# A change to a kernel

A Trainium2 kernel in raw Bass. Each change is traced through the code before it is run; then its result is given, and at the end why.

## The inputs

From the reference program:

~~~python
kernel_name = 'mk_vit_tower_d2_tok_img768_r4_ec25e6'
~~~

The reference program's inputs, by name, type and shape:

~~~text
x: float32 [16, 3, 96, 96]
L0_tok_ln1_g: float32 [768]
L0_tok_ln1_b: float32 [768]
L0_tok_W: float32 [768, 192]
L0_tok_b: float32 [192]
L0_tok_ln2_g: float32 [192]
L0_tok_ln2_b: float32 [192]
L0_tok_cls_token: float32 [192]
L0_tok_pos_embed: float32 [1, 37, 192]
L0_attn_log_slope: float32 [12]
L0_attn_Wq: float32 [192, 192]
L0_attn_Wk: float32 [192, 192]
L0_attn_Wv: float32 [192, 192]
L0_attn_Wo: float32 [192, 192]
L0_attn_Wg1: float32 [192, 16]
L0_attn_Wg2: float32 [16, 192]
L0_attn_ln_w: float32 [192]
L0_attn_ln_b: float32 [192]
L0_ffn_norm1_w: float32 [192]
L0_ffn_w_qkv: float32 [192, 1152]
L0_ffn_w_out: float32 [768, 192]
L0_ffn_norm2_w: float32 [192]
L0_ffn_w_router: float32 [192, 16]
L0_ffn_w_gate_up: float32 [16, 192, 768]
L0_ffn_w_down: float32 [16, 384, 192]
L1_attn_w_qkv: float32 [576, 192]
L1_attn_g_qkv: float32 [192]
L1_attn_w_proj: float32 [192, 192]
L1_attn_g_proj: float32 [192]
L1_ffn_gate_weight: float32 [8, 192]
L1_ffn_gate_bias: float32 [8]
L1_ffn_w1: float32 [8, 128, 192]
L1_ffn_w2: float32 [8, 192, 128]
L1_ffn_w3: float32 [8, 128, 192]
L1_ffn_sw1: float32 [128, 192]
L1_ffn_sw2: float32 [192, 128]
L1_ffn_sw3: float32 [128, 192]
~~~

## The kernel

This version passes the check below. Parts that the changes do not touch are left out, as marked.

~~~python
from contextlib import ExitStack
import numpy as np
import concourse.bass as bass
from concourse import mybir
ALU = mybir.AluOpType
ACT = mybir.ActivationFunctionType
AX = mybir.AxisListType
F32 = mybir.dt.float32
BF16 = mybir.dt.bfloat16
U32 = mybir.dt.uint32
IMAGES = 16
PATCHES = 36
SEQ = PATCHES + 1
PER_TILE = 3
ROWS = PER_TILE * SEQ
TILES = -(-IMAGES // PER_TILE)
GROUP = 3
GROUPS = TILES // GROUP
COLS = GROUP * ROWS
# ... lines 20 to 26 left out
HEADS = 12
HD1 = E // HEADS
HD2 = 64
KV = 3
REP = HEADS // KV
# ... lines 32 to 35 left out
RING = 4
# ... lines 37 to 43 left out
CONST_PARTS = (("ident", 128), ("swap", 128), ("causal", ROWS), ("block", ROWS), ("ahead", ROWS),
# ... lines 45 to 72 left out
def vit_tower(nc, consts, patches, w_patch, ln1_gb, rows_e, pos_rows, cls_rows, slopes, wqk1, wv1, wo1, wg1, wg2,
              norm_cols, wqk2, wv2, wout2, wrouter0, w_gate_up, w_down, w_tern, g_tern, w_gate1, gate_bias,
              w13, w2, out):
    with ExitStack() as ctx:
        S = Semaphores(nc, ctx)
        def sb(name, shape, dt=F32):
            return ctx.enter_context(nc.sbuf_tensor(name, shape, dt))
# ... lines 80 to 104 left out
        ident = const("ident")
        ident_bf = sb("ident_bf", [128, 128], BF16)
        causal_bf = sb("causal_bf", [ROWS, ROWS], BF16)
# ... lines 108 to 153 left out
        PB = 3
        area_e = sb("area_e", [128, 2 * PB * HEADS * ROWS])
        p_buf = part(area_e, 0, ROWS, "s p n", s=PB, p=HEADS, n=ROWS)
        pt_buf = part(area_e, PB * HEADS * ROWS, ROWS, "s p n", s=PB, p=HEADS, n=ROWS)
# ... lines 158 to 173 left out
        qk2 = part(area_c, 0, 128, "m n", m=8, n=TILES * ROWS)
# ... lines 175 to 177 left out
        o2_t = patch_t
# ... lines 179 to 232 left out
        psum = [ctx.enter_context(nc.psum_tensor(f"slot{n}", [128, 2, 512], F32)) for n in range(RING)]
        def by_tile(slot, width=E, rows=ROWS):
            return slot[:].rearrange("p b (s x) -> p (b s) x", s=2)[0:rows, 0:GROUP, 0:width]
        def tile_cols(t):
            return slice(t * ROWS, (t + 1) * ROWS)
# ... lines 238 to 243 left out
        def on_tiles(ap, n=GROUP):
            return ap.unsqueeze(1).to_broadcast([ap.shape[0], n, ap.shape[1]])
        def along(ap, n):
            return ap.unsqueeze(2).to_broadcast([ap.shape[0], ap.shape[1], n])
        slot_of = {}
        ring = {"uses": 0, "freed": [[] for _ in range(RING)]}
        def take(pe, key, *freed_by):
            n = ring["uses"] % RING
            for s, value in ring["freed"][n]:
                pe.wait_ge(S[s], value)
            ring["freed"][n] = list(freed_by)
            ring["uses"] += 1
            slot_of[key] = psum[n]
            return psum[n]
# ... lines 258 to 269 left out
        def _(pe):
            mm, tr = nc.tensor.matmul, nc.tensor.transpose
            def rows_to_columns(src, g, key, ready, *freed_by):
                slot = take(pe, key, *freed_by)
                for i, t in enumerate(group_tiles(g)):
                    at = slice(i * ROWS, (i + 1) * ROWS)
                    tr(slot[:, 0, at], src[:, t, 0:128], ident[0:ROWS, 0:ROWS])
                    for half in range(2):
                        last = mm(slot[64 * half:64 * half + 64, 1, at], src[:, t, 128:E], ident[0:ROWS, 0:ROWS],
                                  start=True, stop=True)
                last.then_inc(S[ready], 1)
            def project_rows(lhs, w, g, key, ready, *freed_by):
                slot = take(pe, key, *freed_by)
                for i, t in enumerate(group_tiles(g)):
                    dst = by_tile(slot, w.shape[2])[:, i, :]
                    for c, rows in enumerate((128, E - 128)):
                        last = mm(dst, lhs[0:rows, c, tile_cols(t)], w[0:rows, c, :], start=(c == 0), stop=(c == 1))
                last.then_inc(S[ready], 1)
            def project_ints_rows(w, g, key, ready, *freed_by):
                slot = take(pe, key, *freed_by)
                for i, t in enumerate(group_tiles(g)):
                    for c in range(2):
                        last = mm(by_tile(slot, w.shape[2])[:, i, :], q_int_t[:, c, tile_cols(t)], w[:, c, :],
                                  start=(c == 0), stop=(c == 1))
                last.then_inc(S[ready], 1)
            def packed_pairs(pairs, columns):
                for outs, w in pairs:
                    for b in range(2):
                        mm(outs[b], w[:, b, :], columns[:, 0, :], start=True, stop=False, skip_group_check=True)
                for outs, w in pairs:
                    for b in range(2):
                        half = slice(64 * b, 64 * b + 64)
                        last = mm(outs[b], w[half, 2, :], columns[half, 1, :], start=False, stop=True,
                                  skip_group_check=True)
                return last
            pe.wait_ge(S["ident_loaded"], 16)
            for g in range(GROUPS):
                pe.wait_ge(S["patch_normed"], g + 1)
                for u in range(PCH // 2):
                    freed = ([("patch_t_dve", u + 1), ("patch_t_act", u + 1)] if g == 0
                             else [("patch_t_act", PCH // 2 + 2 * (u + 1))])
                    slot = take(pe, ("patch_t", g, u), *freed)
                    for b in range(2):
                        c = 2 * u + b
                        for i, t in enumerate(group_tiles(g)):
                            last = tr(slot[:, b, i * ROWS:(i + 1) * ROWS], patch_x[:, t, c * 128:(c + 1) * 128],
                                      ident[0:ROWS, 0:ROWS])
# ... lines 317 to 320 left out
                slot = take(pe, ("embed", g), ("embed_biased", g + 1))
                for i, t in enumerate(group_tiles(g)):
                    for c in range(PCH):
                        last = mm(by_tile(slot)[:, i, :], patch_t[:, c, tile_cols(t)], wp_sb[:, c, :],
# ... lines 325 to 328 left out
            for g in range(GROUPS):
# ... lines 330 to 333 left out
                for m in range(3):
                    slot = take(pe, ("qk1", g, m), ("qk1_silu", 3 * g + m + 1))
# ... lines 336 to 338 left out
                slot = take(pe, ("g1", g), ("g1_copied", g + 1))
                for c, rows in enumerate((128, 64)):
                    last = mm(slot[0:KH, 0, 0:COLS], wg1_sb[0:rows, c, :], x_t[0:rows, c, gcols(g)], start=(c == 0),
# ... lines 342 to 344 left out
                for u, parts in enumerate(((0, 1), (2,))):
                    slot = take(pe, ("gate1", g, u), ("gate1_tanh", 2 * g + u + 1))
                    for b, m in enumerate(parts):
                        last = mm(slot[:, b, 0:COLS], wg2_sb[:, m, :], g1_t[:, gcols(g)], start=True, stop=True)
                    last.then_inc(S["gate1_done"], 1)
            def energies(t):
                for jp in range(2):
                    slot = take(pe, ("energy", t, jp), ("energy_decayed", 2 * t + jp + 1))
                    for m in range(3):
                        for b in range(2):
                            r = 32 * (2 * jp + b)
                            last = mm(slot[0:ROWS, b, m * ROWS:(m + 1) * ROWS], qk1[r:r + 32, 1, m, tile_cols(t)],
                                      qk1[r:r + 32, 0, m, tile_cols(t)], start=True, stop=True)
                    last.then_inc(S["energy_done"], 1)
            def decay_values(t):
                slot = take(pe, ("decay_out", t), ("o1_gated", t + 1))
                pe.wait_ge(S["energy_decayed"], 2 * t + 2)
                for m in range(3):
                    for j in range(4):
                        at = t * E + (4 * m + j) * HD1
                        last = mm(slot[32 * j:32 * j + 32, 0, m * ROWS:(m + 1) * ROWS], v1_wide[:, at:at + 32],
                                  p_buf[:, t % PB, j * 3 + m, :], start=True, stop=True)
# ... lines 367 to 370 left out
            def keep_warm(times, bank=None):
                if bank is None:
                    n = ring["uses"] % RING
                    for s, value in ring["freed"][n]:
                        pe.wait_ge(S[s], value)
                    bank = psum[n][:, 0, :]
                for _ in range(times):
                    mm(bank, ident_bf[:], ident_bf[:].unsqueeze(1).to_broadcast([128, 4, 128]), start=True, stop=True)
            def project_out1(g):
                pe.wait_ge(S["o1_gated"], 3 * g + 3)
                slot = take(pe, ("attn1", g), ("attn1_normed", g + 1))
                for i, t in enumerate(group_tiles(g)):
                    for m in range(3):
                        last = mm(by_tile(slot)[:, i, :], o1_c[:, m, tile_cols(t)], wo1_sb[:, m, :],
                                  start=(m == 0), stop=(m == 2))
                last.then_inc(S["attn1_done"], 1)
            for t in range(TILES):
# ... lines 388 to 390 left out
                if t == GROUP + 2:
                    keep_warm(8, slot_of[("decay_out", t - 2)][:, 1, :])
                energies(t)
                if t:
                    decay_values(t - 1)
            keep_warm(20, slot_of[("decay_out", TILES - 2)][:, 1, :])
            decay_values(TILES - 1)
            pe.wait_ge(S["w_attn2_loaded"], 64)
            def project_qk2(g, u):
                n = 4 * g + u
                slot = take(pe, ("qk2", g, u), ("qk2_raw", n + 1))
                packed_pairs([((slot[:, 0, 0:COLS], slot[:, 1, 0:COLS]), wqk2_sb[:, u])],
                             x_t[:, :, gcols(g)]).then_inc(S["qk2_done"], 1)
            def swap_qk2(g, u):
                n = 4 * g + u
                pe.wait_ge(S["qk2_raw"], n + 1)
                slot = take(pe, ("swap", g, u), ("qk2_sin", n + 1))
                for b in range(2):
                    last = mm(slot[:, b, 0:COLS], const("swap"), raw[:, n % 2, b, :], start=True, stop=True)
                last.then_inc(S["qk2_swapped"], 1)
            for g in range(GROUPS):
                pe.wait_ge(S["x_normed"], 2 + g + 1)
                rows_to_columns(xn, g, ("x1_t", g), "x_turned", ("x_t_ready", 2 + g + 1))
                if g == 0:
                    project_out1(1)
                pe.wait_ge(S["x_t_ready"], 2 + g + 1)
                for u in range(4):
                    project_qk2(g, u)
                    if u:
                        swap_qk2(g, u - 1)
# ... lines 421 to 447 stand in the diff
                    last.then_inc(S["probs_turned"], 1)
# ... lines 449 to 455 stand in the diff
                        last = mm(slot[64 * half:64 * half + 64, b, 0:heads * ROWS], v2[:, t, kv, :],
                                  pt_buf[:, t % PB, first:first + heads, :], start=True, stop=True)
                last.then_inc(S["attended"], 1)
            def project_out2(g):
                pe.wait_ge(S["o2_t_ready"], 3 * g + 3)
                slot = take(pe, ("attn2", g), ("hh_ready", g + 1))
                for i, t in enumerate(group_tiles(g)):
                    for c in range(6):
                        last = mm(by_tile(slot)[:, i, :], o2_t[:, c, tile_cols(t)], wout2_sb[:, c, :],
                                  start=(c == 0), stop=(c == 5))
                last.then_inc(S["attn2_done"], 1)
# ... lines 467 to 483 stand in the diff
                rows_to_columns(hh, g, ("m_t", g), "x_turned", ("m_t_ready", g + 1))
# ... lines 485 to 492 stand in the diff
            project_out2(1)
            router_logits(0)
            turn_moe_rows(1)
            keep_warm(4)
            router_logits(1)
            def feed_up(n, w, columns):
                for part in range(2):
                    take(pe, ("ff", n, part), ("ff_silu" if part == 0 else "ff_hidden", n + 1))
                gate, up = slot_of[("ff", n, 0)], slot_of[("ff", n, 1)]
                for g in range(GROUPS):
                    for part, slot in enumerate((gate, up)):
                        mm(slot[:, g, 0:live_cols(g)], w[:, part, :], columns[:, 0, gcols(g, live_cols(g))],
                           start=True, stop=False, skip_group_check=True)
                for g in range(GROUPS):
                    for part, slot in enumerate((gate, up)):
                        half = slice(64 * part, 64 * part + 64)
                        last = mm(slot[:, g, 0:live_cols(g)], w[half, 2, :], columns[half, 1, gcols(g, live_cols(g))],
                                  start=False, stop=True, skip_group_check=True)
                last.then_inc(S["ff_up"], 2)
            def feed_down(n, down, pieces, hidden_after):
                for g in range(GROUPS):
                    slot = take(pe, ("down", n, g), ("ff_added", GROUPS * n + g + 1))
                    pe.wait_ge(S["ff_hidden"], hidden_after)
                    for i, t in enumerate(group_tiles(g)):
                        rows = min(ROWS, TOKENS - t * ROWS)
                        for c in range(pieces):
                            last = mm(by_tile(slot, rows=rows)[:, i, :], hid[:, n % 2, c, t * ROWS:t * ROWS + rows],
                                      down[:, c, :], start=(c == 0), stop=(c == pieces - 1))
                    last.then_inc(S["ff_down"], 1)
            keep_warm(9)
            pe.wait_ge(S["hot_ready"], 1)
            slot = take(pe, "ranks", ("ranks_used", 1))
            mm(slot[0:ROWS, 0, 0:(TILES + 1) * EXPERTS0], before_bf[0:ROWS, 0:ROWS], hot_bf[:], start=True, stop=False)
            for t in range(TILES):
                rows = min(ROWS, TOKENS - t * ROWS)
                last = mm(slot[0:ROWS, 0, (t + 1) * EXPERTS0:(TILES + 1) * EXPERTS0], ones_bf[0:rows, 0:ROWS],
                          on_tiles(hot_bf[0:rows, t, :], TILES - t), start=False, stop=(t == TILES - 1))
            last.then_inc(S["ranks_done"], 1)
            keep_warm(28)
            pe.wait_ge(S["slots_found"], 1)
            slot = take(pe, "slot_ids", ("slots_ready", 1))
            for k in range(2):
                for t in range(TILES):
                    rows = min(ROWS, TOKENS - t * ROWS)
                    n = k * TILES + t
                    last = mm(slot[:, 0, 0:2 * BLOCKS], at_position[0:rows, n, :],
                              block_id[0:rows, n].rearrange("p a n -> p (a n)"), start=(n == 0), stop=(n == 2 * TILES - 1))
            last.then_inc(S["slot_ids_done"], 1)
            def sum_tern():
                pe.wait_ge(S["tern_summed"], 2)
                slot = take(pe, "tern_sum", ("tern_mean_ready", 1))
                mm(slot[:, 0, 0:2], ones[0:KH, :], tern_abs[:], start=True, stop=True).then_inc(S["tern_sum_done"], 1)
            def run_blocks(when):
                blocks = STAGES[when]
                def turn_block(n):
                    pe.wait_ge(S[f"{when}_in{n % XB}"], 16 * (n // XB + 1))
                    slot = take(pe, (when, "turned", n), (f"{when}_columns", n + 1))
                    for c in range(2):
                        last = tr(slot[:, 0, c * BLOCK:(c + 1) * BLOCK], xb[:, n % XB, c * 128:(c + 1) * 128], ident)
                    last.then_inc(S[f"{when}_turned"], 1)
                def block_up(n):
                    pe.wait_ge(S[f"{when}_columns"], n + 1)
                    pe.wait_ge(S[f"expert_loaded{blocks[n] % HELD}"], 32 * (blocks[n] // HELD + 1))
                    slot = take(pe, (when, "up", n), (f"{when}_hidden", n + 1))
                    w = expert_up(blocks[n])
                    for gate_or_up in range(2):
                        for m in range(FF0 // 128):
                            at = gate_or_up * FF0 + m * 128
                            mm(slot[:, gate_or_up, m * BLOCK:(m + 1) * BLOCK], w[:, at:at + 128], xb_t[:, n % 2, 0, :],
                               start=(m == 0), stop=False, skip_group_check=True)
                    for m in range(FF0 // 128):
                        at = FULL + m * 128
                        for gate_or_up in range(2):
                            half = slice(64 * gate_or_up, 64 * gate_or_up + 64)
                            last = mm(slot[:, gate_or_up, m * BLOCK:(m + 1) * BLOCK], w[half, at:at + 128],
                                      xb_t[half, n % 2, 1, :], start=False, stop=True, skip_group_check=True)
                    last.then_inc(S[f"{when}_up"], 2)
                def block_down(n):
                    pe.wait_ge(S[f"{when}_hidden"], n + 1)
                    slot = take(pe, (when, "down", n), (f"{when}_out", n + 1))
                    for c in range(3):
                        last = mm(slot[:, 0, 0:E], hid_t[:, n % 2, c, :], expert_down(blocks[n])[:, c, :],
# ... lines 575 to 587 left out
                ring["freed"] = [[] for _ in range(RING)]
            keep_warm(16)
# ... lines 590 to 594 left out
            def turn_ints(g, n):
                pe.wait_ge(S["quantised"], n + 1)
                slot = take(pe, ("ints_t", n), ("ints_t_ready", n + 1))
                view = slot[:].bitcast(BF16)
                for c in range(2):
                    for i, t in enumerate(group_tiles(g)):
                        last = tr(view[0:KH, c, i * 112:i * 112 + ROWS], q_int[:, t, c * KH:(c + 1) * KH],
                                  ident_bf[0:ROWS, 0:ROWS])
                last.then_inc(S["ints_turned"], 1)
            def project_ints(g):
                turn_ints(g, g)
                slot = take(pe, ("dq", g), ("dq_ready", g + 1))
                for i, t in enumerate(group_tiles(g)):
                    pe.wait_ge(S["diag_ready"], t + 1)
                    last = mm(slot[:, 0, i * ROWS:(i + 1) * ROWS], ones[0:ROWS, :], diag[:, t % 2, :],
# ... lines 610 to 613 left out
                for m in range(3):
                    slot = take(pe, ("qk3", g, m), ("k3_scaled", 3 * g + m + 1), ("q3_copied", 3 * g + m + 1))
                    for b in range(2):
                        for c in range(2):
                            at = b * 384 + m * 128
                            last = mm(slot[:, b, 0:COLS], tern[:, c, at:at + 128], q_int_t[:, c, gcols(g)],
# ... lines 620 to 622 left out
            def masked_scores3(t):
                n = TILES + t
                for jp in range(2):
                    slot = take(pe, ("score3", t, jp), ("below_max", 2 * t + jp + 1))
                    for b in range(2):
                        mm(slot[0:ROWS, b, 0:COLS], ident_bf[0:ROWS, 0:ROWS], on_tiles(block_bf[:], 3),
                           start=True, stop=False, skip_group_check=True)
                    for m in range(3):
                        for b in range(2):
                            r = 32 * (2 * jp + b)
                            last = mm(slot[0:ROWS, b, m * ROWS:(m + 1) * ROWS], qk3[r:r + 32, 0, m, tile_cols(t)],
                                      qk3[r:r + 32, 1, m, tile_cols(t)], start=False, stop=True, skip_group_check=True)
                    last.then_inc(S["score_done"], 1)
            def attend3(t):
                n = TILES + t
                pe.wait_ge(S["probs_t_dve"], n + 1)
                pe.wait_ge(S["probs_t_act"], n + 1)
                slot = take(pe, ("attend3", t), ("o3_columns", t + 1))
                for m in range(3):
                    for j in range(4):
                        p = 3 * j + m
                        at = (t * HEADS + 4 * m + j) * (HD1 + 1)
                        last = mm(slot[32 * j:32 * j + 32, 0, m * ROWS:(m + 1) * ROWS], v3_wide[:, at:at + 32],
                                  pt_buf[:, n % PB, p, :], start=True, stop=True)
                last.then_inc(S["attended"], 1)
            def turn_back3(t):
                pe.wait_ge(S["o3_columns"], t + 1)
                slot = take(pe, ("o3_rows", t), ("o3_scaled", t + 1))
                for m in range(3):
                    last = tr(slot[0:ROWS, 0, m * 128:(m + 1) * 128], o3_c[:, t % 2, m * ROWS:(m + 1) * ROWS], ident)
                last.then_inc(S["o3_turned"], 1)
            keep_warm(75)
            project_ints(0)
            keep_warm(8)
            for t in range(TILES):
# ... lines 658 to 663 left out
                if t >= 1:
                    turn_probs(TILES, t - 1)
# ... lines 666 to 672 left out
            turn_probs(TILES, TILES - 1)
# ... lines 674 to 678 left out
            keep_warm(18)
            turn_ints(0, 2)
            project_out3(0)
            keep_warm(12)
            turn_ints(1, 3)
            project_out3(1)
            keep_warm(5)
            pe.wait_ge(S["w_ff1_loaded"], 64)
            order = [EXPERTS1] + list(range(EXPERTS1))
# ... lines 688 to 690 left out
            for g in range(GROUPS):
                if g:
                    keep_warm(6)
                pe.wait_ge(S["x_normed"], 6 + g + 1)
                rows_to_columns(xn, g, ("x4_t", g), "x_turned", ("x_t_ready", 4 + g + 1))
                if not shared:
                    shared = [take(pe, ("ff", 0, part), ("ff_silu" if part == 0 else "ff_hidden", 1)) for part in range(2)]
# ... lines 698 to 708 left out
        def _(sp):
            def load(dst, src, sem):
                sp.dma_start(dst, src).then_inc(S[sem], 16)
            for t in group_tiles(0):
                load(patch_all[:, t, :], patches[t], "patch_loaded0")
            load(ident, consts[:, 0:128], "ident_loaded")
# ... lines 715 to 788 left out
        def _(pool):
# ... lines 790 to 811 left out
            nc.gpsimd.tensor_copy(causal_bf[:], const("causal", ROWS))
            nc.gpsimd.tensor_copy(block_bf[:], const("block", ROWS))
            nc.gpsimd.tensor_copy(before_bf[:], const("before"))
            nc.gpsimd.tensor_copy(ident_bf[:], ident).then_inc(S["masks_made"], 1)
# ... lines 816 to 818 left out
            for g in range(GROUPS):
                pool.wait_ge(S["h0_ready"], g + 1)
                nc.gpsimd.tensor_tensor(h[1][:, gt(g), :], h[0][:, gt(g), :], on_tiles(re_sb[:, 4, :]),
# ... lines 822 to 839 left out
            def scaled_probs(t, u):
                pool.wait_ge(S["sums_inverted"], 2 * t + u + 1)
                heads = slice(8 * u, 8 + 4 * u)
                p = p_buf[:, t % PB, heads, :]
                nc.gpsimd.tensor_tensor(p, p, along(rsum[:, t:t + 1, heads].rearrange("p t h -> p (t h)"), ROWS),
                                        ALU.mult).then_inc(S["probs_scaled"], 1)
# ... lines 846 to 884 left out
        def _(act):
            fn = nc.scalar.activation
            act.wait_ge(S["ln1_loaded"], 16)
            for g in range(GROUPS):
                for u in range(PCH // 2):
                    act.wait_ge(S["patch_turned"], 3 * g + u + 1)
                    for b in ((1,) if g == 0 else (0, 1)):
                        c = 2 * u + b
                        fn(patch_t[:, c, gcols(g)], slot_of[("patch_t", g, u)][:, b, 0:COLS], ACT.Identity,
# ... lines 894 to 896 left out
            for hd in range(HEADS):
                last = fn(decay[:, hd % 4, hd // 4, :], const("ahead", ROWS), ACT.Exp, scale=slope_sb[:, hd:hd + 1])
            last.then_inc(S["decay_exp"], 1)
            def columns(key, turned, n, g, dst, ready):
                act.wait_ge(S[turned], n)
                fn(dst[:, :, gcols(g)], slot_of[key][:, :, 0:COLS], ACT.Copy).then_inc(S[ready], 1)
            for g in range(GROUPS):
                columns(("x0_t", g), "x_turned", g + 1, g, x_t, "x_t_ready")
                for m in range(3):
                    act.wait_ge(S["qk1_done"], 3 * g + m + 1)
                    fn(qk1[:, :, m, gcols(g)], slot_of[("qk1", g, m)][:, :, 0:COLS], ACT.Silu).then_inc(S["qk1_silu"], 1)
                act.wait_ge(S["v1_done"], g + 1)
                fn(v1[:, gt(g), :], by_tile(slot_of[("v1", g)]), ACT.Silu).then_inc(S["v1_silu"], 1)
                act.wait_ge(S["g1_done"], g + 1)
                fn(g1_t[:, gcols(g)], slot_of[("g1", g)][0:KH, 0, 0:COLS], ACT.Copy).then_inc(S["g1_copied"], 1)
                for u, parts in enumerate((slice(0, 2), slice(2, 3))):
                    act.wait_ge(S["gate1_done"], 2 * g + u + 1)
                    fn(gate1[:, parts, gcols(g)], slot_of[("gate1", g, u)][:, 0:2 - u, 0:COLS], ACT.Tanh,
                       scale=0.5).then_inc(S["gate1_tanh"], 1)
            act.wait_ge(S["norm_cols_loaded"], 16)
            for g in range(GROUPS):
                act.wait_ge(S["x_turned"], 2 + g + 1)
                for c in range(2):
                    last = fn(x_t[:, c, gcols(g)], slot_of[("x1_t", g)][:, c, 0:COLS], ACT.Copy,
                              scale=ncol_sb[:, c, 0:1])
                last.then_inc(S["x_t_ready"], 1)
                for u in range(4):
                    n = 4 * g + u
                    act.wait_ge(S["qk2_done"], n + 1)
                    if n >= 2:
                        act.wait_ge(S["qk2_swapped"], n - 1)
                        act.wait_ge(S["qk2_cos"], n - 1)
                    fn(raw[:, n % 2], slot_of[("qk2", g, u)][:, :, 0:COLS], ACT.Copy).then_inc(S["qk2_raw"], 1)
                act.wait_ge(S["v2_done"], g + 1)
                src = by_tile(slot_of[("v2", g)])
                for i, t in enumerate(group_tiles(g)):
                    last = fn(v2[:, t, :, :], src[:, i, :].rearrange("p (k d) -> p k d", k=KV), ACT.Copy)
                last.then_inc(S["v2_copied"], 1)
            def exps(n, unit, heads, src):
                act.wait_ge(S["nmax_ready"], 2 * n + unit + 1)
                if n >= PB:
                    act.wait_ge(S["probs_turned"], 2 * (n - PB + 1))
                for i in range(heads):
                    at = 8 * unit + i
                    last = fn(p_buf[:, (TILES + n) % PB, at, :], src(i), ACT.Exp, bias=nmax[:, n, at:at + 1],
                              accum_out=rsum[:, n, at:at + 1])
                last.then_inc(S["probs"], 1)
            def turned_probs(n):
# ... lines 945 to 963 stand in the diff
                    columns2(t - 2)
            turned_probs(TILES - 1)
            columns2(TILES - 2)
            columns2(TILES - 1)
            for g in range(GROUPS):
                act.wait_ge(S["x_turned"], 4 + g + 1)
                for c in range(2):
                    last = fn(m_t[:, c, gcols(g)], slot_of[("m_t", g)][:, c, 0:COLS], ACT.Copy,
                              scale=ncol_sb[:, c, 1:2])
                last.then_inc(S["m_t_ready"], 1)
            act.wait_ge(S["top0_ready"], 1)
            fn(pair_w[:, 1, :], rt[0][:, :, 1], ACT.Exp).then_inc(S["router_exp"], 1)
            def run_blocks(when):
                blocks = STAGES[when]
                def block_columns(n):
                    act.wait_ge(S[f"{when}_turned"], n + 1)
                    if n >= 2:
                        act.wait_ge(S[f"{when}_up"], 2 * (n - 1))
                    for c in range(2):
                        last = fn(xb_t[:, n % 2, c, :], slot_of[(when, "turned", n)][:, 0, c * BLOCK:(c + 1) * BLOCK],
                                  ACT.Copy, scale=ncol_sb[:, c, 1:2])
                    last.then_inc(S[f"{when}_columns"], 1)
                block_columns(0)
                for n in range(len(blocks)):
                    if n + 1 < len(blocks):
                        block_columns(n + 1)
                    act.wait_ge(S[f"{when}_up"], 2 * n + 1)
                    if n >= 2:
                        act.wait_ge(S[f"{when}_hidden"], n - 1)
                    fn(sb_silu[:, n % 2, :], slot_of[(when, "up", n)][:, 0, 0:3 * BLOCK],
# ... lines 994 to 999 left out
            def silu(n):
# ... lines 1001 to 1003 left out
                for g in range(GROUPS):
                    last = fn(silu_buf[:, n % 2, gcols(g, live_cols(g))], slot_of[("ff", n, 0)][:, g, 0:live_cols(g)],
                              ACT.Silu)
                last.then_inc(S["ff_silu"], 1)
            def int_columns(n, g):
                act.wait_ge(S["ints_turned"], n + 1)
                view = slot_of[("ints_t", n)][:].bitcast(BF16)
                for c in range(2):
                    last = fn(q_int_t[:, c, gcols(g)].rearrange("p (i x) -> p i x", x=ROWS),
                              view[0:KH, c, 0:3 * 112].rearrange("p (i x) -> p i x", x=112)[:, :, 0:ROWS], ACT.Copy)
                last.then_inc(S["ints_t_ready"], 1)
            def scales_and_queries(g):
                int_columns(g, g)
                act.wait_ge(S["dq_done"], 3 * g + 3)
                fn(dq[:, gcols(g)], slot_of[("dq", g)][:, 0, 0:COLS], ACT.Copy).then_inc(S["dq_ready"], 1)
                for m in range(3):
                    act.wait_ge(S["qk3_done"], 3 * g + m + 1)
                    fn(qk3[:, 0, m, gcols(g)], slot_of[("qk3", g, m)][:, 0, 0:COLS], ACT.Copy).then_inc(S["q3_copied"], 1)
            def columns3(t):
# ... lines 1023 to 1025 left out
                fn(o3_c[:, t % 2, :], slot_of[("attend3", t)][:, 0, 0:COLS], ACT.Copy).then_inc(S["o3_columns"], 1)
            for g in range(GROUPS):
                scales_and_queries(g)
            for t in range(TILES):
                n = TILES + t
                for jp in range(2):
                    act.wait_ge(S["below_max"], 2 * t + jp + 1)
                    p = p_buf[:, (TILES + n) % PB, 6 * jp:6 * jp + 6, :]
                    fn(p, p, ACT.Exp, scale=q_scale[:, t:t + 1]).then_inc(S["probs"], 1)
# ... lines 1035 to 1046 left out
            for g in range(GROUPS):
                act.wait_ge(S["logits1_done"], g + 1)
                fn(lg[:, gt(g), 0:EXPERTS1], by_tile(slot_of[("logits1", g)], EXPERTS1),
# ... lines 1050 to 1057 left out
        def _(dve):
# ... lines 1059 to 1064 left out
            def statistics(norm, g, src, square=False, pieces=1, rms=None, plain=True, begun=0):
                width = src.shape[2] // pieces
                for i, t in enumerate(group_tiles(g)):
                    if i < begun:
                        continue
                    for p in range(pieces):
                        last = v.bn_stats(stats[:, t, p, :], src[:, i, p * width:(p + 1) * width])
# ... lines 1072 to 1085 left out
            def normalise(norm, g, dst, src, centre=True, rms=None):
                scale = norm if rms is None else rms
                dve.wait_ge(S["norm_rstd"], nth(scale, g))
                for i, t in enumerate(group_tiles(g)):
                    r = rstd[:, scale, t:t + 1]
                    if centre:
                        last = v.tensor_scalar(dst[:, i, :], src[:, i, :], mv[:, norm, t, 0:1], r, ALU.subtract, ALU.mult)
                    else:
                        last = v.tensor_scalar(dst[:, i, :], src[:, i, :], r, None, ALU.mult)
# ... lines 1095 to 1111 left out
            for g in range(GROUPS):
                dve.wait_ge(S["embed_done"], g + 1)
                v.tensor_tensor(y0[:, gt(g), :], by_tile(slot_of[("embed", g)]), on_tiles(re_sb[:, 0, :]),
# ... lines 1115 to 1119 left out
                after(v.tensor_tensor(z0[:, gt(g), :], z0[:, gt(g), :], on_tiles(gm_rows[:]), ALU.mult))
                v.tensor_tensor(h[0][:, gt(g), :], z0[:, gt(g), :], on_tiles(add_rows[:]),
# ... lines 1122 to 1128 left out
            v.tensor_tensor(flat, flat, on_tiles(keep, HEADS), ALU.mult).then_inc(S["decay_ready"], 1)
            dve.wait_ge(S["decay_ready"], 1)
            def gated(t):
                dve.wait_ge(S["decay_out_done"], t + 1)
                dve.wait_ge(S["gate1_tanh"], 2 * (t // GROUP) + 2)
                v.scalar_tensor_tensor(o1_c[:, :, tile_cols(t)], gate1[:, :, tile_cols(t)], 1.0,
                                       slot_of[("decay_out", t)][:, 0, 0:COLS].rearrange("p (m n) -> p m n", m=3),
                                       ALU.add, ALU.mult).then_inc(S["o1_gated"], 1)
            def decayed(t):
                for jp in range(2):
                    dve.wait_ge(S["energy_done"], 2 * t + jp + 1)
                    if t >= PB:
                        dve.wait_ge(S["decay_out_done"], t - PB + 1)
                    v.tensor_tensor(p_buf[:, t % PB, 6 * jp:6 * jp + 6, :].rearrange("p (b m) n -> p b (m n)", b=2),
# ... lines 1143 to 1148 left out
            def h1_and_statistics(g):
# ... lines 1150 to 1152 left out
                after(v.tensor_tensor(z0[:, gt(g), :], z0[:, gt(g), :], on_tiles(re_sb[:, 3, :]), ALU.mult))
# ... lines 1154 to 1174 left out
            def rotated(g, u):
                n = 4 * g + u
                dve.wait_ge(S["qk2_swapped"], n + 1)
                for b in range(2):
                    last = v.tensor_tensor(rsin[:, n % 2, b, :].rearrange("p (i s) -> p i s", s=SEQ),
                                           slot_of[("swap", g, u)][:, b, 0:COLS].rearrange("p (i s) -> p i s", s=SEQ),
                                           sin[:, u // 3, :].unsqueeze(1).to_broadcast([128, COLS // SEQ, SEQ]),
                                           ALU.mult)
                last.then_inc(S["qk2_sin"], 1)
                dve.wait_ge(S["qk2_sin"], n + 1)
                dve.wait_ge(S["qk2_cos"], n + 1)
                v.tensor_tensor(qk2[:, 2 * u:2 * u + 2, gcols(g)], rsin[:, n % 2], rcos[:, n % 2],
                                ALU.add).then_inc(S["qk2_rotated"], 1)
            decay_norm_statistics(1)
            h1_and_statistics(1)
            rotated(0, 0)
            rotated(0, 1)
            gqa_rows(1)
            rotated(0, 2)
            rotated(0, 3)
            x2_rows(1)
            for u in range(4):
                rotated(1, u)
            def negative_max(n, unit, src, per):
                dve.wait_ge(S["score_done"], 2 * n + unit + 1)
                at = (8 if n < TILES else 6) * unit
                dst = nmax[:, n % TILES, at:at + 2 * per].rearrange("p (b i) -> p b i", b=2)
                return v.tensor_reduce(dst, src, AX.X, ALU.max, negate=True)
            def turned_probs(n):
                dve.wait_ge(S["probs_turned"], 2 * n + 1)
# ... lines 1205 to 1218 stand in the diff
                inverted_sums(t, 0)
                inverted_sums(t, 1)
            turned_probs(TILES - 1)
            def moe_rows(g):
                normalise(RMS_MOE, g, xr[:, gt(g), 0:E], hh[:, gt(g), :], centre=False).then_inc(S["x_normed"], 1)
            for g in range(GROUPS):
                dve.wait_ge(S["attn2_done"], g + 1)
                v.tensor_tensor(hh[:, gt(g), :], by_tile(slot_of[("attn2", g)]), x2[:, gt(g), :],
                                ALU.add).then_inc(S["hh_ready"], 1)
                dve.wait_ge(S["hh_ready"], g + 1)
                statistics(RMS_MOE, g, hh[:, gt(g), :], square=True)
                if g == 0:
                    moe_rows(0)
            for g in range(GROUPS):
                dve.wait_ge(S["logits0_done"], g + 1)
                v.tensor_copy(lg[:, gt(g), :], by_tile(slot_of[("logits0", g)], EXPERTS0)).then_inc(S["logits0_copied"], 1)
                dve.wait_ge(S["logits0_copied"], g + 1)
                for t in group_tiles(g):
                    last = v.max(top[:, t, :], lg[:, t, :])
                after(last)
                for t in group_tiles(g):
                    last = v.max_index(top_i[:, t, :], top[:, t, :], lg[:, t, :])
                after(last)
                if g == 0:
                    moe_rows(1)
            after(v.tensor_copy(top_f[:], top_i[:, :, 0:2]))
            iota = on_tiles(const("iota", ROWS), TILES)
            dve.wait_ge(S["pool_consts"], 1)
            for k in range(2):
                last = v.tensor_tensor(hot[:, k], iota, along(top_f[:, :, k], EXPERTS0), ALU.is_equal)
# ... lines 1249 to 1269 left out
            v.scalar_tensor_tensor(rt[2][:], rank, float(BLOCK), on_tiles(share[:, 3, :], TILES), ALU.is_ge, ALU.mult)
            last = v.tensor_tensor(rt[3][:], rank, on_tiles(const("own_slot", ROWS), TILES), ALU.add)
# ... lines 1272 to 1286 left out
            after(v.tensor_tensor(in_block[:], on_tiles(const("block_at", ROWS), 2 * TILES),
                                  spread(slot_tile[:, 1, :], BLOCKS), ALU.is_equal))
            v.tensor_tensor(at_position[:], on_tiles(const("position", ROWS), 2 * TILES),
# ... lines 1290 to 1311 left out
            def tern_means():
                dve.wait_ge(S["tern_sum_done"], 1)
                for n, count in enumerate((3 * E * E, E * E)):
# ... lines 1315 to 1319 left out
            def tern_rounded():
                for n, cols in enumerate((slice(0, 5 * E), slice(5 * E, 6 * E))):
# ... lines 1322 to 1383 left out
            def add_expert(n, dst, weight):
                for g in range(GROUPS):
                    dve.wait_ge(S["ff_down"], GROUPS * n + g + 1)
                    for i, t in enumerate(group_tiles(g)):
# ... lines 1388 to 1391 left out
            def gained(g, norm, src, gain, centre):
                for i, t in enumerate(group_tiles(g)):
                    if centre:
                        last = v.scalar_tensor_tensor(qa[:, t, :], src[:, i, :], mv[:, norm, t, 0:1], gt_sb[:, gain, :],
                                                      ALU.subtract, ALU.mult)
                    else:
                        last = v.tensor_tensor(qa[:, t, :], src[:, i, :], gt_sb[:, gain, :], ALU.mult)
# ... lines 1399 to 1422 left out
            def quantised_rows(g):
# ... lines 1424 to 1426 left out
                for t in group_tiles(g):
                    if t >= 2:
                        dve.wait_ge(S["dq_done"], t - 1)
                    v.tensor_scalar(diag[:, t % 2, :], ident[0:ROWS, 0:ROWS], amax[:, t, 3:4], None,
                                    ALU.mult).then_inc(S["diag_ready"], 1)
            def keys_and_values3(g):
# ... lines 1433 to 1438 left out
                src = by_tile(slot_of[("v3", g)])
                for i, t in enumerate(group_tiles(g)):
                    last = v.tensor_scalar(v3[:, t, :, 0:HD1], src[:, i, :].rearrange("p (k d) -> p k d", k=HEADS),
                                           amax[:, t, 3:4], None, ALU.mult)
                last.then_inc(S["v3_scaled"], 1)
            def below_max3(t):
                n = TILES + t
                if n >= PB:
                    dve.wait_ge(S["probs_turned"], 2 * (n - PB + 1))
                for jp in range(2):
                    src = slot_of[("score3", t, jp)][0:ROWS, :, 0:COLS].rearrange("p b (i x) -> p b i x", x=ROWS)
                    after(negative_max(n, jp, src, 3))
                    heads = slice(6 * jp, 6 * jp + 6)
                    v.tensor_tensor(p_buf[:, (TILES + n) % PB, heads, :].rearrange("p (b i) x -> p b i x", b=2), src,
                                    nmax[:, t, heads].rearrange("p (b i) -> p b i", b=2).unsqueeze(3).to_broadcast(
                                        [ROWS, 2, 3, ROWS]), ALU.add).then_inc(S["below_max"], 1)
            def scaled3(t):
                dve.wait_ge(S["o3_turned"], t + 1)
                src = slot_of[("o3_rows", t)][0:ROWS, 0, 0:384].rearrange("p (i d) -> p i d", d=32)
                after(v.reciprocal(rsum[:, t, :], src[:, :, HD1]))
                v.tensor_tensor(o3[:, t, :].rearrange("p (i d) -> p i d", d=HD1), src[:, :, 0:HD1],
# ... lines 1460 to 1482 left out
            def h3_rows(g):
                dve.wait_ge(S["attn3_done"], g + 1)
                src = by_tile(slot_of[("attn3", g)])
                for i, t in enumerate(group_tiles(g)):
                    last = v.scalar_tensor_tensor(h[3][:, t, :], src[:, i, :], amax[:, t, 3:4], h[2][:, t, :],
# ... lines 1488 to 1508 left out
            after(v.tensor_tensor(rt[0][:, :, 0:8], score, on_tiles(gb_sb[:], TILES), ALU.add))
# ... lines 1510 to 1512 left out
            def two_largest(values, width, hot):
# ... lines 1514 to 1520 left out
                numbers = on_tiles(const("iota", ROWS)[:, 0:width], TILES)
# ... lines 1522 to 1545 left out
def constants():
    c = np.zeros((128, CONST_WIDTH), np.float32)
    def put(name, value):
        at, width = CONST_AT[name]
        c[:value.shape[0], at:at + width] = value.reshape(value.shape[0], width)
    put("ident", np.eye(128))
# ... lines 1552 to 1554 left out
    same = r[:, None] // SEQ == r[None, :] // SEQ
# ... lines 1556 to 1584 left out
def kernel(**inputs):
# ... lines 1586 to 1647 left out
    for name, value in arrays.items():
        arrays[name] = value = np.ascontiguousarray(value)
        args.append(nc.dram_tensor(name, value.shape, mybir.dt.from_np(value.dtype), kind="ExternalInput").ap())
# ... lines 1651 to 1654 left out
~~~

## The check

Each version is built for the chip and then run in the instruction-level simulator with its race detector on. The run must end, and the outputs must be finite and agree with the reference within bounds. A version can fail by a data race, a semaphore race, a deadlock, NaN or inf, wrong values, a read of memory that it has not written, or a refusal by the build. The simulator fills memory that was never written with NaN and refuses most reads of bytes that still belong to an earlier tile. The race detector takes semaphore waits and drains, with what follows from them, as order. Queue order serves between TensorE's matmuls and transposes, except in the row-tile case below; on another engine it does not order a compute instruction's write after an earlier compute instruction's read, whatever the distance. It also counts as data races, when nothing orders them, two engines on one PSUM bank and 32-partition quadrant, reads included; two matmuls from different row tiles of one tiling mode into one bank and quadrant; and two Pool instructions in which different Q7 cores both read or both write the same 16 partitions, the cores being counted from each operand's start partition. A wait on an engine's compute instruction covers its earlier compute instructions. Most reads of SBUF or PSUM bytes last written under another tensor's name are refused, padding included.

## Change 1, to the kernel above

~~~diff
--- before.py
+++ after.py
@@ -421,27 +421,53 @@
                 project_rows(x_t, wv2_sb, g, ("v2", g), "v2_done", ("v2_copied", g + 1))
                 swap_qk2(g, 3)
             pe.wait_ge(S["masks_made"], 1)
-            def masked_scores2(t):
-                for u, heads in enumerate((REP, 2)):
-                    slot = take(pe, ("score2", t, u), ("probs", 2 * t + u + 1))
-                    for b in range(2):
-                        mm(slot[0:ROWS, b, 0:heads * ROWS], ident_bf[0:ROWS, 0:ROWS],
-                           on_tiles(causal_bf[:], heads), start=True, stop=False, skip_group_check=True)
-                    for i in range(heads):
-                        for b in range(2):
-                            q, k = (i, 6) if u == 0 else (4 + i, 7)
-                            r = 64 * b
-                            last = mm(slot[0:ROWS, b, i * ROWS:(i + 1) * ROWS], qk2[r:r + 64, q, tile_cols(t)],
-                                      qk2[r:r + 64, k, tile_cols(t)], start=False, stop=True, skip_group_check=True)
+            left = [list(freed) for freed in ring["freed"]]
+            def free_before(n):
+                for s, value in left[n]:
+                    pe.wait_ge(S[s], value)
+                left[n] = []
+            def masked_score2(t, bank, i, q, k, half):
+                r = 64 * half
+                return mm(bank[0:ROWS, i * ROWS:(i + 1) * ROWS], qk2[r:r + 64, q, tile_cols(t)], qk2[r:r + 64, k, tile_cols(t)],
+                          start=False, stop=True, skip_group_check=True)
+            def mask2(bank):
+                mm(bank[0:ROWS, 0:REP * ROWS], ident_bf[0:ROWS, 0:ROWS], on_tiles(causal_bf[:], REP), start=True, stop=False,
+                   skip_group_check=True)
+            def first_scores2(t):
+                free_before(0)
+                if t:
+                    pe.wait_ge(S["probs"], 2 * t - 1)
+                for half in range(2):
+                    mask2(psum[0][:, half])
+                for i in range(REP):
+                    for half in range(2):
+                        last = masked_score2(t, psum[0][:, half], i, i, 6, half)
+                last.then_inc(S["score_done"], 1)
+            def last_scores2(t, half):
+                if half == 0:
+                    free_before(1)
+                    if t:
+                        pe.wait_ge(S["probs"], 2 * t)
+                    mask2(psum[1][:, 0])
+                for i in range(2):
+                    last = masked_score2(t, psum[1][:, 0], 2 * half + i, 4 + i, 7, half)
+                if half:
                     last.then_inc(S["score_done"], 1)
+            def turn_probs2(t, u):
+                free_before(2 - u)
+                pe.wait_ge(S["probs_scaled"], 2 * t + u + 1)
+                if t:
+                    pe.wait_ge(S[("probs_t_dve", "probs_t_act")[u]], t)
+                for i in range((8, 4)[u]):
+                    bank = psum[2][:, i // 4] if u == 0 else psum[1][:, 1]
+                    last = tr(bank[0:ROWS, (i % 4) * ROWS:(i % 4 + 1) * ROWS], p_buf[:, t % PB, 8 * u + i, :],
+                              ident[0:ROWS, 0:ROWS])
+                last.then_inc(S["probs_turned"], 1)
             def turn_probs(base, t):
                 for u, heads in enumerate((8, 4)):
                     n = base + t
                     slot = take(pe, ("probs_t", n, u), ("probs_t_dve" if u == 0 else "probs_t_act", n + 1))
-                    if base == 0:
-                        pe.wait_ge(S["probs_scaled"], 2 * n + u + 1)
-                    else:
-                        pe.wait_ge(S["probs"], 2 * n + 2)
+                    pe.wait_ge(S["probs"], 2 * n + 2)
                     for i in range(heads):
                         last = tr(slot[0:ROWS, i // 4, (i % 4) * ROWS:(i % 4 + 1) * ROWS],
                                   p_buf[:, (TILES + n) % PB, 8 * u + i, :], ident[0:ROWS, 0:ROWS])
@@ -449,7 +475,10 @@
             def attend2(t):
                 pe.wait_ge(S["probs_t_dve"], t + 1)
                 pe.wait_ge(S["probs_t_act"], t + 1)
-                slot = take(pe, ("attend2", t), ("o2_t_ready", t + 1))
+                free_before(3)
+                if t:
+                    pe.wait_ge(S["o2_t_ready"], t)
+                slot = psum[3]
                 for b, at, heads, kvs in ((0, 0, 4, (0, 1)), (1, 8, 2, (2, 2))):
                     for half, kv in enumerate(kvs):
                         first = at + half * heads
@@ -467,17 +496,19 @@
             for t in range(TILES):
                 pe.wait_ge(S["qk2_rotated"], 4 * (t // GROUP) + 4)
                 pe.wait_ge(S["v2_copied"], t // GROUP + 1)
-                if t == 2:
-                    keep_warm(10, slot_of[("probs_t", 0, 1)][:, 1, :])
-                masked_scores2(t)
+                first_scores2(t)
+                last_scores2(t, 0)
+                if t == 0:
+                    free_before(2)
+                    keep_warm(1, psum[2][:, 0])
+                else:
+                    turn_probs2(t - 1, 0)
+                last_scores2(t, 1)
+                if t == 0:
+                    keep_warm(12, psum[2][:, 0])
                 if t >= 1:
-                    if t == 1:
-                        keep_warm(5)
-                    else:
-                        keep_warm(4, slot_of[("probs_t", t - 2, 1)][:, 1, :])
-                    turn_probs(0, t - 1)
+                    turn_probs2(t - 1, 1)
                 if t >= 2:
-                    keep_warm(4, slot_of[("probs_t", t - 1, 1)][:, 1, :])
                     attend2(t - 2)
             def turn_moe_rows(g):
                 pe.wait_ge(S["hh_ready"], g + 1)
@@ -485,8 +516,12 @@
             def router_logits(g):
                 pe.wait_ge(S["m_t_ready"], g + 1)
                 project_rows(m_t, wr0_sb, g, ("logits0", g), "logits0_done", ("logits0_copied", g + 1))
+            ring["uses"] += -ring["uses"] % RING
+            ring["freed"] = [[("probs", 2 * TILES - 1)], [("probs", 2 * TILES), ("probs_t_act", TILES)],
+                             [("probs_t_dve", TILES)], [("o2_t_ready", TILES)]]
             project_out2(0)
-            turn_probs(0, TILES - 1)
+            turn_probs2(TILES - 1, 0)
+            turn_probs2(TILES - 1, 1)
             attend2(TILES - 2)
             attend2(TILES - 1)
             turn_moe_rows(0)
@@ -945,19 +980,18 @@
                 act.wait_ge(S["probs_turned"], 2 * n + 2)
                 if n >= PB:
                     act.wait_ge(S["attended"], n - PB + 1)
-                fn(pt_buf[:, n % PB, 8:12, :], slot_of[("probs_t", n, 1)][0:ROWS, 0, 0:4 * ROWS].rearrange(
-                    "p (i x) -> p i x", x=ROWS), ACT.Copy).then_inc(S["probs_t_act"], 1)
+                bank = psum[1][:, 1] if n < TILES else slot_of[("probs_t", n, 1)][:, 0]
+                fn(pt_buf[:, n % PB, 8:12, :], bank[0:ROWS, 0:4 * ROWS].rearrange("p (i x) -> p i x", x=ROWS), ACT.Copy).then_inc(S["probs_t_act"], 1)
             def columns2(t):
                 act.wait_ge(S["attended"], t + 1)
                 for b, c in enumerate((slice(0, 4), slice(4, 6))):
                     heads = 4 - 2 * b
-                    last = fn(o2_t[:, c, tile_cols(t)], slot_of[("attend2", t)][:, b, 0:heads * ROWS].rearrange(
+                    last = fn(o2_t[:, c, tile_cols(t)], psum[3][:, b, 0:heads * ROWS].rearrange(
                         "p (i n) -> p i n", n=ROWS), ACT.Copy)
                 last.then_inc(S["o2_t_ready"], 1)
             for t in range(TILES):
-                s0, s1 = slot_of[("score2", t, 0)], slot_of[("score2", t, 1)]
-                exps(t, 0, 8, lambda i: s0[0:ROWS, i // 4, (i % 4) * ROWS:(i % 4 + 1) * ROWS])
-                exps(t, 1, 4, lambda i: s1[0:ROWS, i // 2, (i % 2) * ROWS:(i % 2 + 1) * ROWS])
+                exps(t, 0, 8, lambda i: psum[0][0:ROWS, i // 4, (i % 4) * ROWS:(i % 4 + 1) * ROWS])
+                exps(t, 1, 4, lambda i: psum[1][0:ROWS, 0, i * ROWS:(i + 1) * ROWS])
                 if t >= 1:
                     turned_probs(t - 1)
                 if t >= 2:
@@ -1205,14 +1239,16 @@
                 if n >= PB:
                     dve.wait_ge(S["attended"], n - PB + 1)
                 v.tensor_copy(pt_buf[:, n % PB, 0:8, :].rearrange("p (b i) x -> p b (i x)", b=2),
-                              slot_of[("probs_t", n, 0)][0:ROWS, :, 0:4 * ROWS]).then_inc(S["probs_t_dve"], 1)
+                              (psum[2] if n < TILES else slot_of[("probs_t", n, 0)])[0:ROWS, :, 0:4 * ROWS]).then_inc(
+                                  S["probs_t_dve"], 1)
             def inverted_sums(t, u):
                 dve.wait_ge(S["probs"], 2 * t + u + 1)
                 heads = slice(8 * u, 8 + 4 * u)
                 v.reciprocal(rsum[:, t, heads], rsum[:, t, heads]).then_inc(S["sums_inverted"], 1)
             for t in range(TILES):
                 for u, per in enumerate((4, 2)):
-                    src = slot_of[("score2", t, u)][0:ROWS, :, 0:per * ROWS].rearrange("p b (i x) -> p b i x", x=ROWS)
+                    src = (psum[0][0:ROWS, :, 0:4 * ROWS].rearrange("p b (i x) -> p b i x", x=ROWS) if u == 0 else
+                           psum[1][0:ROWS, 0, 0:4 * ROWS].rearrange("p (b i x) -> p b i x", b=2, x=ROWS))
                     negative_max(t, u, src, per).then_inc(S["nmax_ready"], 1)
                 if t >= 1:
                     turned_probs(t - 1)
~~~

### Trace

1. The diff, hunk by hunk.
- Hunk 1 (TensorE): `masked_scores2` gives way to `first_scores2` (both banks of `psum[0]`), `last_scores2` (bank 0 of `psum[1]`, both halves of the contraction rows) and `turn_probs2` (both banks of `psum[2]` for u=0, bank 1 of `psum[1]` for u=1). `left` and `free_before` hold the ring's old waits. `turn_probs` loses its `base == 0` branch.
- Hunk 2: `attend2` writes `psum[3]` after `free_before(3)` and `o2_t_ready >= t`.
- Hunk 3: the tile loop is reordered; `keep_warm` targets `psum[2][:, 0]` at t=0 only.
- Hunk 4: `ring["uses"]` is rounded up to a multiple of 4 and `ring["freed"]` is set by hand, before `project_out2(0)`; the tail calls `turn_probs2(5, 0)` and `turn_probs2(5, 1)`.
- Hunk 5 (ScalarE): `turned_probs`, `columns2` and `exps` read the fixed slots.
- Hunk 6 (VectorE): `turned_probs` and `negative_max` read the fixed slots.

2. Constants. ROWS = 3·37 = 111, TILES = ceil(16/3) = 6, GROUPS = 2, REP = 4, PB = 3, RING = 4. A slot is `[128, 2, 512]` fp32, two banks. The widest new output is 4·111 = 444 columns, within one bank of 512. No new tensor is allocated. All new PSUM operands belong to TensorE (write), ScalarE or VectorE (read).

3. `first_scores2`. `mask2` opens each bank with `start=True` over columns 0:444, partitions 0:111; the scores add with `start=False` at columns i·111. Half 0 (partitions 0:64) goes to bank 0, half 1 (64:128) to bank 1, so the two row tiles have separate banks. May tile t overwrite `psum[0]` too early? It waits `probs >= 2*t - 1`: 1 at t=1, 5 at t=3, 9 at t=5, the value that `exps(t-1, 0)` gives. That `exps` waited `nmax_ready >= 2(t-1)+1`, so VectorE's reduce is finished too. At t=0 `free_before(0)` applies the old waits. Closed by that wait.

4. `last_scores2`, reuse of bank 0 of `psum[1]`. `probs >= 2*t` is `exps(t-1, 1)`, behind `nmax_ready >= 2t`. Both readers are done. Columns are `2 * half + i`: 0, 1 for half 0 and 2, 3 for half 1. The old reader took head i from bank `i // 2`, column `i % 2`; the new one takes column i of one bank, the same head order. The VectorE view `p (b i x)` with b=2, x=111 gives i=2, matching `per = 2`. `score_done` still rises twice per tile.

5. `last_scores2`, row tiles. Half 0 reads `qk2[0:64]`, half 1 reads `qk2[64:128]`, and both now write `psum[1][0:111, 0]`: one bank, all four quadrants. The Trainium skill's "PSUM — Partial Sum Buffer" states that different row tiles may not use one bank at the same time, that software must synchronise them, and that disjoint columns do not help. The check says queue order does not serve across row tiles. What orders the half-1 matmuls after the half-0 ones?
- No half-0 matmul carries an increment: `if half: last.then_inc(S["score_done"], 1)`. Half 1 has no wait of its own, since the waits sit under `if half == 0`.
- t=0: between the halves stand `free_before(2)` and `keep_warm(1, psum[2][:, 0])`. `left[2]` was filled by a `take` before the loop; its value is reached by ScalarE or VectorE from matmuls issued earlier than the half-0 scores, so it does not follow from them. The warm matmul uses all 128 rows and writes another bank, with no semaphore and no drain.
- t=1..5: `turn_probs2(t-1, 0)` stands between. It waits `probs_scaled >= 2(t-1)+1` and `probs_t_dve >= t-1`, both descending from tile t-1 or earlier, not from tile t's half-0 matmuls. Its transposes are again full-height work in another slot.
A full-height matmul in between is plain queue order, and the check counts only waits and drains across row tiles. Whether the detector chains order through such a matmul is not stated, and the Trainium skill does not say. On the printed rule the pair is unordered, first at t=0.

6. `turn_probs2`. For u=0, `free_before(2)`; eight transposes into `psum[2][:, i // 4]`, after `probs_t_dve >= t`, VectorE's copy of tile t-1. For u=1, `free_before(1)` is already empty; four transposes into bank 1 of `psum[1]` after `probs_t_act >= t`. Bank 1 is a different bank from the scores. `p_buf[:, t % PB]` equals `(TILES + t) % PB` because 6 mod 3 = 0. The t=0 warm matmuls into `psum[2][:, 0]` precede any reader there, which waits `probs_turned >= 1`. Sound. The removed `keep_warm` calls aimed at named banks had no waits; `keep_warm(5)` waited only to protect its own write.

7. `attend2(t)`. `o2_t_ready >= t` is `columns2(t-1)`. In the loop, t runs 0..3 at iterations 2..5; ScalarE issues `columns2(t-1)` in its iteration t+1, needing only `attended >= t`. Its two halves differ in output partitions (column tiles), not rows. No cycle inside the loop.

8. The tail. After the reset `ring["uses"] % 4 = 0`. `project_out2(0)` waits `o2_t_ready >= 3` (ScalarE iteration 4), then takes `psum[0]` after `probs >= 11`, `exps(5, 0)`, which needs `probs_turned >= 2·(5-3+1) = 6`; the loop delivered 10. Reachable. `turn_probs2(5, 0)` waits `probs_scaled >= 11` and `probs_t_dve >= 5`; `turn_probs2(5, 1)` waits `probs_scaled >= 12` and `probs_t_act >= 5`; both come from iteration 5 of the other engines. `attend2(4)` needs `o2_t_ready >= 4`, from `columns2(3)`; `attend2(5)` needs `probs_t_act >= 6` and `o2_t_ready >= 5`, in ScalarE's order `turned_probs(5)`, `columns2(4)`. All reachable.

9. Ring after the tail. `turn_moe_rows(0)` takes `psum[1]` after `probs >= 12` and `probs_t_act >= 6`. `project_out2(1)` waits `o2_t_ready >= 6` and takes `psum[2]` after `probs_t_dve >= 6`. `router_logits(0)` takes `psum[3]` after `o2_t_ready >= 6`. VectorE reads `psum[0]` after `attn2_done >= 1`, and `turn_moe_rows(1)` retakes it after `hh_ready >= 1`. `left` was emptied for slots 0, 1, 2 at t=0 and slot 3 at `attend2(0)`. The later `turn_probs(TILES, t)` keeps its `probs >= 2n+2` wait, and its readers use `slot_of` for n >= 6. Every handover has its wait.

10. Weighing. Counts, head order, shapes and slot handovers close, and no wait cycle appears. One fault remains: step 5, two 64-row tiles writing bank 0 of `psum[1]` with only full-height TensorE work between them, on every tile and every schedule, first at t=0. The remaining doubt is whether the detector accepts the intervening matmul as separation. The forecast is a data race reported at the first half-1 score matmul of tile 0.

Verdict before the run: it fails with a data race (chance of passing: 36 in 100).

### Result

The version failed with a data race.

~~~text
PsumBankConflict: PSUM bank conflict (core 0): PE WRITE(slot1) and the earlier PE WRITE(slot1) both use PSUM bank 2, partitions 0-31, and nothing orders them: the earlier instruction is PE instruction #417 and engine PE is only synchronized with PE instructions through #402. PSUM collision: two Tensor Engine matmuls from different row tiles (stationary operands at SBUF partitions 0 and 64, tiling mode 64x128) write the same PSUM bank quadrant (partitions 0-110 and 0-110) without ordering. The PE array runs different row tiles of one tiling mode concurrently; on trn2 this is NRT error 1004 (PSUM_COLLISION) at 4 or more fp32 columns per matmul and silently wrong sums at 1-2 columns.
Prior Instruction I-583 :  PE Matmult out=[dt.float32@slot1_set+111:[[1024, 111], [1, 111]]] in=[dt.float32@area_c_set+4662:[[5328, 64], [1, 111]], dt.float32@area_c_set+3330:[[5328, 64], [1, 111]]] start_tensor_calc=False stop_tensor_calc=True tile_size=(64, 128) tile_position=(0, 0) 
Current Instruction I-586 :  PE Matmult out=[dt.float32@slot1_set+222:[[1024, 111], [1, 111]]] in=[dt.float32@area_c_set+345654:[[5328, 64], [1, 111]], dt.float32@area_c_set+343656:[[5328, 64], [1, 111]]] start_tensor_calc=False stop_tensor_calc=True tile_size=(64, 128) tile_position=(64, 0) 
~~~

## Trying a fix

Step 5 found this fault: PE #417 (I-583, partition-0 stationary, slot1 column 111) is half 0's last score, while I-586 (partition 64, column 222) begins half 1; PE is synchronized only through #402. Half 0's completion must be waited on before half 1.

~~~diff
--- before.py
+++ after.py
@@ -442,6 +442,5 @@
                 for i in range(REP):
                     for half in range(2):
-                        last = masked_score2(t, psum[0][:, half], i, i, 6, half)
-                last.then_inc(S["score_done"], 1)
+                        masked_score2(t, psum[0][:, half], i, i, 6, half)
             def last_scores2(t, half):
                 if half == 0:
@@ -450,8 +449,9 @@
                         pe.wait_ge(S["probs"], 2 * t)
                     mask2(psum[1][:, 0])
+                else:
+                    pe.wait_ge(S["score_done"], 2 * t + 1)
                 for i in range(2):
                     last = masked_score2(t, psum[1][:, 0], 2 * half + i, 4 + i, 7, half)
-                if half:
-                    last.then_inc(S["score_done"], 1)
+                last.then_inc(S["score_done"], 1)
             def turn_probs2(t, u):
                 free_before(2 - u)
~~~

The first `score_done` increment of a tile moves to half 0's last matmul, also covering the earlier `psum[0]` scores, and half 1 waits for `2 * t + 1`. There are still two increments per tile. Half 0 needs only `probs >= 2 * t` from tile t-1, so the later signal closes no cycle. The chief remaining risk is a PSUM or ring fault hidden behind the first report. Chance of passing: 88 in 100.

The patched version passed the check.

The pass confirms that waiting for half 0 before half 1 removes the reported conflict and closes no cycle; it was not run on a chip. The patch cures the fault, with more order than needed: the first `score_done` increment now follows half 0, so `negative_max(t, 0)` loses its overlap with those matmuls. The printed lines show no other place to mend.

## Why change 1 failed

Row tiles of one tiling mode that share a bank and quadrant need a wait or a drain between them; queue order does not serve. The rule comes from the message and the check, and the Trainium skill's "PSUM — Partial Sum Buffer" agrees. The passing kernel wrote `slot[0:ROWS, b, ...]` with `r = 64 * b`, which gave each row tile its own bank. Overlap would harm a chip; whether the full-height matmul in between already prevents it there was not run.

The trace in hindsight. Steps 5 and 10 decided the case and hold; step 10 named the instruction that the message reports. One number in step 2 is false, without effect on the verdict: the widest new output is not 444 columns, since each `keep_warm` matmul into `psum[2][:, 0]` writes 4·128 = 512, exactly one bank. The result settles the doubt of steps 5 and 10: the detector does not accept the intervening `keep_warm` matmul as separation. The failing run stopped at tile 0, so it says nothing of the pair at t=1..5, with `turn_probs2` in between; the patched version puts the wait there too and passed. Step 8 assigned `probs_scaled` values 11 and 12 to iteration 5, though the GpSimd loop calling `scaled_probs` is left out.

To carry over. When a change packs matmuls from different row tiles of one tiling mode (here operands that start at partitions 0 and 64) into one PSUM bank and quadrant, check that a drain, or a wait that covers the first row tile's last matmul there, stands before the second row tile's matmuls. The increment waited for may sit on that matmul or on a later TensorE matmul or transpose. Disjoint columns or an unrelated matmul in between do not count as order for the check.
